# A change to a kernel

A Trainium2 kernel in Tile. Each change is traced through the code before it is run; then its result is given, and at the end why.

## The inputs

From the reference program:

~~~python
kernel_name = 'mk_decoder_postln_d1_seqx_r4_27f9b8'
~~~

The reference program's inputs, by name, type and shape:

~~~text
x: float32 [2, 1024, 256]
ctx_1024: float32 [2, 77, 256]
L0_attn_Wq: float32 [256, 1024]
L0_attn_Wk: float32 [256, 1024]
L0_attn_Wv: float32 [256, 1024]
L0_attn_Wo: float32 [1024, 256]
L0_attn_bo: float32 [256]
L0_xattn_w_q: float32 [256, 1024]
L0_xattn_w_k: float32 [256, 1024]
L0_xattn_w_v: float32 [256, 1024]
L0_xattn_w_o: float32 [1024, 256]
L0_ffn_w_r: float32 [256, 1]
L0_ffn_b_r: float32 [1]
L0_ffn_W1: float32 [256, 1024]
L0_ffn_b1: float32 [1024]
L0_ffn_W2: float32 [1024, 256]
L0_ffn_b2: float32 [256]
~~~

## The kernel

This version passes the check below. Parts that the changes do not touch are left out, as marked.

~~~python
from contextlib import ExitStack
import concourse.bass as bass
import concourse.tile as tile
from concourse import mybir
from concourse._compat import with_exitstack
from concourse.masks import make_causal_mask, make_identity, make_upper_triangular
F32 = mybir.dt.float32
U32 = mybir.dt.uint32
AF = mybir.ActivationFunctionType
ALU = mybir.AluOpType
AX = mybir.AxisListType
PSUM = bass.MemoryType.PSUM
DRAM = bass.MemoryType.DRAM
P, R32 = 128, 32
B, T, C = 2, 1024, 256
H, D = 16, 64
INNER = H * D
S = 77
FF = 1024
NT = T // P
NC = C // P
NP = INNER // P
NF = FF // P
NB = 512
KEEP = T // 2
SCALE = D**-0.5
EPS = 1e-5
MASKED = -1e30
# ... lines 29 to 52 left out
):
    nc = tc.nc
    V, A, G, TE = nc.vector, nc.scalar, nc.gpsimd, nc.tensor
    const = ctx.enter_context(tc.tile_pool(name="const", bufs=1))
    xpool = ctx.enter_context(tc.tile_pool(name="x", bufs=2))
    work = ctx.enter_context(tc.tile_pool(name="work", bufs=2))
    small = ctx.enter_context(tc.tile_pool(name="small", bufs=4))
    dram = ctx.enter_context(tc.tile_pool(name="dram", bufs=2, space=DRAM))
    turn = [0]
    def evacuate(dst, src):
        turn[0] ^= 1
        if turn[0]:
            V.tensor_copy(dst, src)
        else:
            A.copy(dst, src)
    ident = const.tile([P, P], F32)
    make_identity(nc, ident)
    causal = const.tile([P, P], F32)
    make_causal_mask(nc, causal, MASKED)
    neg_half = const.tile([P, 1], F32)
    G.memset(neg_half, -0.5)
    ones = const.tile([P, P], F32)
    G.memset(ones, 1.0)
    earlier = const.tile([P, P], F32)
    make_upper_triangular(nc, earlier, diag=False)
    place = const.tile([P, NT], F32)
    G.iota(place, [[P, NT]], 0, 1, allow_small_or_imprecise_dtypes=True)
    def transposed_tile(dst, src, i, pool):
        pt = pool.tile([P, NC, P], F32, tag="t", name="pt_x")
        for c in range(NC):
            TE.transpose(pt[:, c, :], src[:, i, c * P : (c + 1) * P], ident)
        evacuate(dst[:, :, i * P : (i + 1) * P], pt)
    def layernorm(dst, y):
        st = small.tile([P, 6], F32, tag="st", name="st")
        V.bn_stats(st, y)
        mv = small.tile([P, 2], F32, tag="mv", name="mv", bufs=8)
        V.bn_aggr(mv, st)
        ve = small.tile([P, 1], F32, tag="ve", name="ve", bufs=8)
        V.tensor_scalar(ve, mv[:, 1:2], EPS, None, ALU.add)
        rs = small.tile([P, 1], F32, tag="rs", name="rs", bufs=8)
        G.tensor_tensor(rs, ve, neg_half, ALU.pow)
        return lambda: V.tensor_scalar(dst, y, mv[:, 0:1], rs, ALU.subtract, ALU.mult)
    def project_tile(attn_t, cols, w, pool, tag):
        po = pool.tile([P, C], F32, tag=tag, name="po_proj")
        for c in range(NP):
            TE.matmul(po, attn_t[:, c, cols], w[:, c, :], start=(c == 0), stop=(c == NP - 1))
        return po
    bo = const.tile([P, C], F32)
    b2 = const.tile([P, C], F32)
    b_r = const.tile([P, 1], F32)
    b1 = const.tile([P, NF], F32)
    w_r = const.tile([P, C], F32)
    cx = const.tile([S, B, C], F32)
# ... lines 106 to 109 left out
    e1 = early.enter_context(tc.tile_pool(name="early1", bufs=1, side="right"))
    e2 = early.enter_context(tc.tile_pool(name="early2", bufs=2, side="right"))
    with (
        tc.tile_pool(name="self2", bufs=2) as s2,
        tc.tile_pool(name="self1", bufs=1) as s1,
        tc.tile_pool(name="ps_s", bufs=2, space=PSUM) as ps_s,
        tc.tile_pool(name="ring", bufs=4, space=PSUM) as ring,
    ):
        cx_t = e1.tile([P, NC, B, S], F32, name="cxT")
        cos = e1.tile([P, T], F32, tag="cos", name="cos")
        sin = e1.tile([P, T], F32, tag="sin", name="sin")
        fence = s1.tile([P, T], F32, name="fence")
        G.memset(fence[:, : T - P], 0.0)
        G.tensor_copy(fence[:, T - P :], causal)
        wo = s1.tile([P, NP, C], F32, name="wo")
        p_t = s1.tile([P, (NT + 1) * NT, P], F32, name="pT")
        attn_d = [dram.tile([NP, P, T], F32, tag="attn", name="attn_d") for _ in range(B)]
        x_ts = {}
        xs = [xpool.tile([P, NT, C + 1], F32, tag="x", name="x_0")]
        def load(t, src):
            return lambda: nc.sync.dma_start(t, src)
        def load_next(h):
            if h == 0:
                xs.append(xpool.tile([P, NT, C + 1], F32, tag="x", name="x_1"))
                G.iota(xs[1][:, :, C], [[P, NT]], T, 1, allow_small_or_imprecise_dtypes=True)
            t = slice(h * NT // 2, (h + 1) * NT // 2)
            nc.sync.dma_start(xs[1][:, t, :C], x[1].rearrange("(t p) c -> p t c", p=P)[:, t, :])
# ... lines 137 to 149 left out
        NH = NT // 2
        def turn_x(b, first, last, pool=None):
            for i in range(first, last, 2):
                if i % NH == 0:
                    x_ts[b, i // NH] = e1.tile([P, NC, NB], F32, tag="xT", name=f"xT_{b}", bufs=3)
                pt = ring.tile([P, NC, 2, P], F32, tag="t", name="pt_x")
# ... lines 156 to 169 left out
        after = mybir.DependencyInfo(mybir.DependencyClass.Sync, mybir.DependencyReason.DATA)
        def begin(dst, src):
            ins = nc.sync.dma_start(dst, src)
            if gate:
                tc.add_manual_dep(ins.ins, gate.pop().ins.name, after, reason="the outputs' instructions come first")
# ... lines 175 to 177 left out
        def split(first, last, most):
            n = 4 if most == 4 and left[0] >= 8 else 2
            if left[0] < n - 1 or last - first < n * P:
                return [slice(first, last)]
            left[0] -= n - 1
            step = -(-(last - first) // n // P) * P
            return [slice(m, min(m + step, last)) for m in range(first, last, step)]
        def fill(n):
            t = ring.tile([P, NB], F32, tag="t", name="unread")
            for _ in range(n):
                TE.matmul(t, ident, ident.unsqueeze(1).to_broadcast([P, NB // P, P]), start=True, stop=True)
        class Pair:
            def __init__(self, n):
                self.n, (self.b, self.hp) = n, keys[n]
                self.pp, self.raw, self.turned, self.p, self.spans = {}, {}, {}, {}, {}
                self.w = self.kq = self.v = self.out = None
            def weights(self):
                if self.w is not None:
                    return
                self.w = e2.tile([P, NC, 3, P], F32, tag="w", name="w_pair")
                cols = slice(self.hp * P, (self.hp + 1) * P)
                for i, w in enumerate((L0_attn_Wk, L0_attn_Wq, L0_attn_Wv)):
                    begin(self.w[:, :, i, :], w.rearrange("(c p) n -> p c n", p=P)[:, :, cols])
            def project(self, of, n):
                if self.kq is None:
                    self.kq = s2.tile([P, 2, T], F32, tag="kq", name="kq")
                pp = self.pp[of, n] = ring.tile([P, NB], F32, tag="t", name="pp_kq")
                for cols in split(0, NB, 4):
                    for c in range(NC):
                        TE.matmul(
                            pp[:, cols], self.w[:, c, "kq".index(of), :], x_ts[self.b, n][:, c, cols],
                            start=(c == 0), stop=(c == NC - 1),
                        )
            def evacuated(self, of, n):
                if n not in self.raw:
                    self.raw[n] = e2.tile([P, 2, NB], F32, tag="raw", name="raw")
                A.copy(self.raw[n][:, "kq".index(of), :], self.pp[of, n])
            def swap(self, n):
                self.turned[n] = e2.tile([P, 2, NB], F32, tag="turned", name="turned")
                src, dst = swapped(self.raw[n]), swapped(self.turned[n])
                for i in range(2):
                    begin(dst[:, i, :], src[:, 1 - i, :])
            def twice(self, table, n):
                return table[:, n * NB : (n + 1) * NB].unsqueeze(1).to_broadcast([P, 2, NB])
            def cosine(self, n, E=G):
                E.tensor_tensor(self.kq[:, :, n * NB : (n + 1) * NB], self.raw[n], self.twice(cos, n), ALU.mult)
            def sine(self, n, E=G):
                E.tensor_tensor(self.turned[n], self.turned[n], self.twice(sin, n), ALU.mult)
            def rotated(self, n, E=G):
                dst = self.kq[:, :, n * NB : (n + 1) * NB]
                E.tensor_tensor(dst, dst, self.turned[n], ALU.add)
            def values(self, n):
                pv = self.pp["v", n] = ring.tile([P, NT // 2, P], F32, tag="t", name="pp_v")
                for i in range(NT // 2):
                    toks = slice(i * P, (i + 1) * P)
                    for c in range(NC):
                        TE.matmul(
                            pv[:, i, :], x_ts[self.b, 2 * n // NT][:, c, toks], self.w[:, c, 2, :],
                            start=(c == 0), stop=(c == NC - 1),
                        )
            def kept(self, n):
                if self.v is None:
                    self.v = e1.tile([P, NT, P], F32, tag="v", name="v")
                    self.v_d = dram.tile([4, R32, NT * P], F32, tag="v", name="v_d")
                A.copy(self.v[:, n : n + NT // 2, :], self.pp["v", n])
            def spread(self):
                begin(self.v_d.rearrange("r k e -> (r k) e"), self.v.rearrange("p n d -> p (n d)"))
            def copies(self):
                self.v4 = s1.tile([P, K4, P], F32, tag="v4", name="v4")
                for r in range(4):
                    (nc.scalar, nc.sync)[r % 2].dma_start(
                        self.v4[r * R32 : (r + 1) * R32, :, :].rearrange("k (c n) d -> k c (n d)", c=4),
                        self.v_d.rearrange("c k e -> k c e"),
                    )
            def scores(self, g):
                if g == 0:
                    self.sums = small.tile([P, 2, NT], F32, tag="sums", name="sums")
                spans, at = [], 0
                self.ps = [ps_s.tile([P, T], F32, tag="s", name="ps_scores") for _ in range(2)]
                for t in groups[g]:
                    end = at + (t + 1) * P
                    spans.append((t, slice(at, end)))
                    m = at
                    while m < end:
                        e = min(m - m % NB + NB, end)
                        for cols in split(m, e, 2):
                            for j in range(2):
                                rows = slice(j * D, (j + 1) * D)
                                TE.matmul(
                                    self.ps[j][:, cols], self.kq[rows, 1, t * P : (t + 1) * P],
                                    self.kq[rows, 0, cols.start - at : cols.stop - at], start=True, stop=True,
                                )
                        m = e
                    at = end
                self.spans[g] = spans
            def least(self, g, j):
                p = self.p[g, j] = s2.tile([P, T], F32, tag="p", name="p", bufs=5)
                neg = self.p[g, j, 0] = small.tile([P, len(groups[g])], F32, tag="neg", name="neg", bufs=6)
                for i, (t, span) in enumerate(self.spans[g]):
                    V.tensor_tensor_reduce(
                        p[:, span], self.ps[j][:, span], fence[:, T - (t + 1) * P :],
                        -SCALE, -MASKED, ALU.add, ALU.min, neg[:, i : i + 1],
                    )
            def exponentials(self, g, j):
                p, neg = self.p[g, j], self.p[g, j, 0]
                for i, (t, span) in enumerate(self.spans[g]):
                    A.activation(
                        p[:, span], p[:, span], AF.Exp, bias=neg[:, i : i + 1], scale=-1.0,
                        accum_out=self.sums[:, j, t : t + 1],
                    )
            def turn(self, g, j):
                for t, span in self.spans[g]:
                    first = (t, NT * (t + 1))[j]
                    step = (NT, 1)[j]
                    V.transpose(
                        p_t[:, first : first + t * step + 1 : step, :],
                        self.p[g, j][:, span].rearrange("p (n k) -> p n k", k=P),
                    )
            def sums_row(self):
                self.pr = ring.tile([2 * NT, P], F32, tag="t", name="pr_sums")
                TE.transpose(self.pr, self.sums.rearrange("p j t -> p (j t)"), ident)
            def inverse(self):
                self.inv = small.tile([2 * NT, P], F32, tag="inv", name="inv", bufs=2)
                V.reciprocal(self.inv, self.pr)
            def flat(self):
                self.inv_d = dram.tile([2, NT * P], F32, tag="inv", name="inv_d")
                begin(self.inv_d.rearrange("j (t q) -> (j t) q", q=P), self.inv)
            def along(self):
                self.over = s1.tile([P, NT, P], F32, tag="over", name="over")
                for j in range(2):
                    begin(
                        self.over[j * D : (j + 1) * D, :, :].rearrange("p t q -> p (t q)"),
                        self.inv_d[j, :].partition_broadcast(D),
                    )
            def output(self, n):
                if n == 0:
                    self.po = [ring.tile([P, NT, R32], F32, tag="t", name="po_self") for _ in range(4)]
                for k in range(4):
                    for j in range(2):
                        first = (NT * n + n, NT * (n + 1) + n)[j]
                        step = (1, NT)[j]
                        last = first + (NT - 1 - n) * step + 1
                        for r in range(k if n == NT - 1 else 0, 4):
                            rows = slice(r * R32, (r + 1) * R32)
                            ins = TE.matmul(
                                self.po[r][j * D : (j + 1) * D, n:, :],
                                self.v4[rows, NT * k + n, j * D : (j + 1) * D],
                                p_t[rows, first:last:step, k * R32 : (k + 1) * R32],
                                start=(n == 0 and k == 0), stop=(n == NT - 1 and k == r),
                            )
                if n in (1, NT - 1) and self.n < len(keys) - 1:
                    gate[:] = [ins]
                elif n == NT - 1:
                    final[:] = [ins]
            def gathered(self, r):
                if self.out is None:
                    self.out = s2.tile([P, NT, P], F32, tag="out", name="out_pair")
                A.copy(self.out[:, :, r * R32 : (r + 1) * R32], self.po[r])
            def gathered_scaled(self, r):
                if self.out is None:
                    self.out = s2.tile([P, NT, P], F32, tag="out", name="out_pair")
                span = slice(r * R32, (r + 1) * R32)
                V.tensor_tensor(self.out[:, :, span], self.po[r], self.over[:, :, span], ALU.mult)
            def scaled(self):
                G.tensor_tensor(self.out, self.out, self.over, ALU.mult)
            def store(self):
                begin(
                    attn_d[self.b][self.hp], self.out.rearrange("p t q -> p (t q)")
                )
        class Closing:
            def __init__(self, b, i):
                self.b, self.i, self.y = b, i, None
            def load(self):
                i, n = self.i, 1
                if self.b == 0:
                    self.n, at = NP, s2.tile([P, NP, P], F32, tag="at", name="attnT")
                else:
# ... lines 355 to 358 left out
                    if n == 2:
                        at = s2.tile([P, 2, T], F32, tag="kq", name="attnT").rearrange("p i (c t) -> p (i c) t", t=2 * P)
                    else:
                        at = s2.tile([P, NP, P], F32, tag="at", name="attnT")
# ... lines 363 to 369 left out
            def project(self):
                self.xb = work.tile([P, C], F32, tag="xb", name="xb", bufs=6)
                G.tensor_tensor(self.xb, xs[self.b][:, self.i, :C], bo, ALU.add)
                if (self.b, self.i) == (0, NT - 1):
                    self.po = ps_s.tile([P, T], F32, tag="s", name="po_proj")[:, :C]
                else:
                    self.po = ring.tile([P, C], F32, tag="t", name="po_proj")
                for c in range(NP):
                    of = self.at[:, c, :] if c < self.n else pairs[c - NP].out[:, self.i, :]
                    TE.matmul(self.po, of, wo[:, c, :], start=(c == 0), stop=(c == NP - 1))
            def keep(self):
                self.y = work.tile([P, C], F32, tag="y", name="y", bufs=6)
                A.copy(self.y, self.po)
                self.po = self.y
            def norm(self):
                if self.y is None:
                    self.y = work.tile([P, C], F32, tag="y", name="y", bufs=6)
                V.tensor_tensor(self.y, self.po, self.xb, ALU.add)
                self.finish = layernorm(xs[self.b][:, self.i, :C], self.y)
# ... lines 389 to 480 left out
        def follow(text):
            for item in text.split():
                step = item.lstrip("0123456789")
                n = int(item[: -len(step)])
                fill(n) if step == "=" else do(n, step)
        half = INNER // 2
        wide, tall = {}, []
        def load_cross(n):
            if n == 0:
                wide["k"] = [e1.tile([P, NC, half], F32, tag="xT", name="w_k2", bufs=3) for _ in range(2)]
                wide["q"] = [e2.tile([P, NC, half], F32, tag="turned", name="w_q2") for _ in range(2)]
                todo = (("k", L0_xattn_w_k), ("q", L0_xattn_w_q))
            else:
                wide["v"] = [e2.tile([P, NC, half], F32, tag="raw", name="w_v2") for _ in range(2)]
                tall.extend(e1.tile([P, NP // 2, C], F32, tag=tag, name="w_o2") for tag in ("cos", "sin"))
# ... lines 496 to 504 left out
        def turn_context():
            pt = ps_s.tile([P, T], F32, tag="s", name="pt_cx")[:, : NC * B * S].rearrange("p (c b s) -> p c b s", c=NC, b=B)
            for b in range(B):
                for c in range(NC):
                    TE.transpose(pt[:, c, b, :], cx[:, b, c * P : (c + 1) * P], ident[:S, :S])
            A.copy(cx_t, pt)
        with tc.manual_schedule():
# ... lines 512 to 523 left out
            for period in range(-8, len(keys)):
                for step, further in steps:
# ... lines 526 to 535 left out
                    if (last - 2, "V7") in done:
                        break
                else:
                    continue
                break
            follow(ending)
        x1s = xs
    HS = H * S
    NK = -(-HS // P)
    def pool(name, bufs, **more):
        return ctx.enter_context(tc.tile_pool(name=name, bufs=bufs, reuse_waits="tile", **more))
    c1 = pool("cross1", 1)
    c2 = pool("cross2", 2)
    ps_x = pool("ps_x", 2, space=PSUM)
    ring = pool("ring2", 4, space=PSUM)
    wqk = c1.tile([P, NC, B, H, S], F32, name="wqk")
    packed = [c1.tile([P, NK, C], F32, name=f"packed_{b}") for b in range(B)]
    vo_d = dram.tile([B, HS, C], F32, tag="vo", name="vo_d", bufs=1)
    class Prepare:
        def __init__(self):
            self.held = ExitStack()
            self.pool = self.held.enter_context(tc.tile_pool(name="prepare", bufs=1, reuse_waits="tile"))
        def context(self, of, keep=evacuate):
            t = self.pool.tile([P, NP, B, S], F32, name=f"{of}T")
            for h2 in range(0, NP, 2):
                pk = ring.tile([P, 2, B, S], F32, tag="t", name=f"pp_{of}2")
                for i in range(2):
                    w, hp = wide[of], h2 + i
                    m = NP // len(w)
                    for c in range(NC):
                        TE.matmul(
                            pk[:, i, :, :].rearrange("p b s -> p (b s)"),
                            w[hp // m][:, c, hp % m * P : (hp % m + 1) * P],
# ... lines 569 to 573 left out
        def turn(self):
            self.wq_t = self.pool.tile([P, NP, C], F32, name="wqT")
            for h2 in range(0, NP, 2):
                pt = ring.tile([P, 2, C], F32, tag="t", name="pt_w")
                w = wide["q"][h2 * 2 // NP]
                for i in range(2):
                    hp = (h2 + i) % (NP // 2)
                    for c in range(NC):
                        TE.transpose(pt[:, i, c * P : (c + 1) * P], w[:, c, hp * P : (hp + 1) * P], ident)
                evacuate(self.wq_t[:, h2 : h2 + 2, :], pt)
        def fold_keys(self, k_t):
            for c in range(NC):
                for h0 in range(0, NP, 3):
                    n = min(3, NP - h0)
                    pa = ps_x.tile([P, 2, NB], F32, tag="sx", name="ps_wqk")
# ... lines 589 to 602 left out
        def fold_values(self, v_t, b, first=0, last=NP, keep=evacuate):
            if first == 0:
                self.vo = self.pool.tile([S, H, C], F32, name=f"vo_{b}")
            vo = self.vo
            heads = vo.rearrange("s (n j) c -> s n j c", j=2)
            for h0 in range(first, last, 2):
                pb = [ring.tile([S, 2, C], F32, tag="t", name="ps_vo") for _ in range(2)]
                for i in range(2):
                    for j in range(2):
                        rows = slice(j * D, (j + 1) * D)
                        n = h0 + i
                        TE.matmul(
                            pb[j][:, i, :], v_t[rows, n, b, :], tall[n * 2 // NP][rows, n % (NP // 2), :],
                            start=True, stop=True,
                        )
                for j in range(2):
                    keep(heads[:, h0 : h0 + 2, j, :], pb[j])
            if last < NP:
                return
            nc.sync.dma_start(vo_d[b].rearrange("(h s) c -> s h c", s=S), vo)
        def pack(self, b, h):
            full = HS // P
            a, e = (0, full // 2) if h == 0 else (full // 2, full)
            nc.sync.dma_start(packed[b][:, a:e, :], vo_d[b, a * P : e * P, :].rearrange("(k p) c -> p k c", p=P))
            if h == 0:
                return
            nc.sync.dma_start(packed[b][: HS - full * P, full, :], vo_d[b, full * P :, :])
    HH = H // 2
    Q = HH // 2
    NK2 = KEEP // P
    rows = out.rearrange("b t c -> (b t) c")
    sync = mybir.DependencyInfo(mybir.DependencyClass.Sync, mybir.DependencyReason.DATA)
    def disjoint(ins, group):
        tc.declare_no_dep(ins.ins, group=group, reason="other rows")
        tc.add_to_no_dep_group(group, ins.ins)
        return ins.ins
    class Router:
        def __init__(self, b):
            self.b, self.x2, self.scattered = b, x1s[b], []
            self.route = fp.tile([P, NT], F32, tag="route", name="route")
            self.count = fp.tile([P, NT], F32, tag="count", name="count")
            self.sums = [fp.tile([P, 4 + NT], F32, tag=f"sum{i}", name="sums") for i in range(4)]
            for t in self.sums:
                G.memset(t, 0.0)
            self.every = f1.tile([P, T], F32, tag="every", name="every")
            self.comp = dram.tile([T, C + 1], F32, tag="comp", name="comp")
        def weigh(self, i):
            dead = fp.tile([P, C], F32, tag="dead", name="dead")
            V.tensor_tensor_reduce(
                dead, self.x2[:, i, :C], w_r, 1.0, b_r, ALU.mult, ALU.add, self.route[:, i : i + 1]
            )
        def spread(self, first, last, copy=A.copy):
            for m in range(first, last, 4):
                e = min(m + 4, last)
                pt = ring.tile([P, 4, P], F32, tag="t", name="pt_r")
                for i in range(m, e):
                    TE.transpose(pt[:, i - m, :], self.route[:, i : i + 1].to_broadcast([P, P]), ident)
                copy(self.every[:, m * P : e * P], pt[:, : e - m, :].rearrange("p i n -> p (i n)"))
        def reach(self, i, first, last):
            dead = fp.tile([P, T], F32, tag="reach", name="reach")
            V.tensor_scalar(
                dead[:, : (last - first) * P], self.every[:, first * P : last * P], self.route[:, i : i + 1],
                self.count[:, i : i + 1] if first else 0.0, ALU.is_ge, ALU.add,
                accum_out=self.count[:, i : i + 1],
            )
        def select(self):
            s0, s1, s2, s3 = self.sums
            V.tensor_scalar(s0[:, 4:], self.count, KEEP - 0.5, None, ALU.is_lt)
            for src, dst, n in ((s0, s1, 1), (s1, s2, 2), (s2, s3, 4)):
                V.tensor_tensor(dst[:, 4:], src[:, 4:], src[:, 4 - n : 4 + NT - n], ALU.add)
        def slots(self):
            s0, s3 = self.sums[0], self.sums[3]
            pp = ring.tile([P, NT + 1], F32, tag="t", name="pp_slot")
            TE.matmul(pp, ones, s3[:, 3:], start=True, stop=False)
            TE.matmul(pp[:, :NT], earlier, s0[:, 4:], start=False, stop=True)
            self.above = fp.tile([P, NT + 1], F32, tag="above", name="above")
            V.tensor_copy(self.above, pp)
            ahead, number = self.above[:, :NT], self.above[:, NT : NT + 1]
            rest = fp.tile([P, NT], F32, tag="rest", name="rest")
            V.scalar_tensor_tensor(rest, place, number, ahead, ALU.add, ALU.subtract)
            less = fp.tile([P, NT], F32, tag="less", name="less")
            V.tensor_tensor(less, ahead, rest, ALU.subtract)
            V.tensor_tensor(less, less, s0[:, 4:], ALU.mult)
            self.slot = fp.tile([P, NT], U32, tag="slot", name="slot")
            V.tensor_tensor(self.slot, rest, less, ALU.add)
        def scatter(self, first, last, behind=None):
            for i in range(first, last):
                ins = G.indirect_dma_start(
                    self.comp[:, :], bass.IndirectOffsetOnAxis(ap=self.slot[:, i : i + 1], axis=0),
                    self.x2[:, i, :], None,
                )
                self.scattered.append(disjoint(ins, f"comp{self.b}"))
                if behind:
                    tc.add_manual_dep(ins.ins, behind.name, sync, reason="the weights of a tile come first")
        def load(self):
            self.left = fp.tile([P, NK2], U32, tag="left", name="left")
            V.tensor_scalar(self.left, place[:, :NK2], self.above[:, NT : NT + 1], None, ALU.is_ge)
            self.kept, self.rows = [], []
            for h in range(2):
                t = f1.tile([P, NK2, C + 1], F32, tag=f"kept{h}", name="kept")
                ins = nc.sync.dma_start(
                    t, self.comp[h * KEEP : (h + 1) * KEEP, :].rearrange("(j p) c -> p j c", p=P)
                )
                for of in self.scattered:
                    tc.add_manual_dep(ins.ins, of.name, sync, reason="all rows are there")
                self.kept.append(t)
        def ready(self):
            x2 = self.kept[0][:, :, :C]
            self.plus = fp.tile([P, NK2, C], F32, tag="plus", name="plus")
            V.tensor_tensor(self.plus, x2, b2.unsqueeze(1).to_broadcast([P, NK2, C]), ALU.add)
            self.double = fp.tile([P, NK2, C], F32, tag="double", name="double")
            V.tensor_tensor(self.double, x2, x2, ALU.add)
        def numbers(self):
            for t in self.kept:
                r = fp.tile([P, NK2], U32, tag="rows", name="rows", bufs=4)
                V.tensor_copy(r, t[:, :, C])
                self.rows.append(r)
        def write(self, h, j, z):
            ins = G.indirect_dma_start(
                rows, bass.IndirectOffsetOnAxis(ap=self.rows[h][:, j : j + 1], axis=0), z, None
            )
            disjoint(ins, "out")
        def turn(self):
            self.x_t = f1.tile([P, NC, KEEP], F32, tag="x2T", name="x2T")
            for j in range(0, NK2, 2):
                pt = ring.tile([P, NC, 2, P], F32, tag="t", name="pt_x")
                for i in range(2):
                    for c in range(NC):
                        TE.transpose(pt[:, c, i, :], self.kept[0][:, j + i, c * P : (c + 1) * P], ident)
                A.copy(self.x_t[:, :, j * P : (j + 2) * P], pt.rearrange("p c i q -> p c (i q)"))
        def hidden(self, f0, midst=None, when=2):
            if f0 == 0:
                self.h_t = f1.tile([P, NF, KEEP], F32, tag="h", name="hT")
            ph = ps_x.tile([P, 2, NB], F32, tag="sx", name="pp_h")
            for f in (f0, f0 + 1):
                for c in range(NC):
                    if midst and (f - f0) * NC + c == when:
                        midst()
                    TE.matmul(
                        ph[:, f - f0, :], w1[:, c, f * P : (f + 1) * P], self.x_t[:, c, :],
                        start=(c == 0), stop=(c == NC - 1),
                    )
            for f in (f0, f0 + 1):
                A.activation(self.h_t[:, f, :], ph[:, f - f0, :], AF.Gelu, bias=b1[:, f : f + 1])
        def layer(self, j):
            po = ring.tile([P, C], F32, tag="t", name="po_ffn")
            for f in range(NF):
                TE.matmul(
                    po, self.h_t[:, f, j * P : (j + 1) * P], w2[:, f, :], start=(f == 0), stop=(f == NF - 1)
                )
            y = fp.tile([P, C], F32, tag="yf", name="y", bufs=5)
            V.tensor_tensor(y, po, self.plus[:, j, :], ALU.add)
            V.copy_predicated(y, self.left[:, j : j + 1].to_broadcast([P, C]), self.double[:, j, :])
            return self.finish(0, j, y)
        def finish(self, h, j, y):
            last = layernorm(y, y)
            def write():
                last()
                self.write(h, j, y)
            return write
        def skipped(self, j):
            x2 = self.kept[1][:, j, :C]
            y = fp.tile([P, C], F32, tag="yf", name="y", bufs=5)
            V.tensor_tensor(y, x2, x2, ALU.add)
            return self.finish(1, j, y)
    e_all = c1.tile([P, 2, NK * P], F32, name="e_all")
    G.memset(e_all[:, :, HS:], 0.0)
    class Tile_:
        def __init__(self, b, i):
            self.b, self.i = b, i
            self.x1 = x1s[b][:, i, :C]
            self.ps = {}
            self.whole = e_all[:, i % 2, :]
            self.e = self.whole[:, :HS].rearrange("p (h s) -> p h s", s=S)
        def turn(self):
            self.x_t = c2.tile([P, NC, P], F32, tag="x1T", name="x1T", bufs=3)
            pt = ring.tile([P, NC, P], F32, tag="t", name="pt_x")
            for c in range(NC):
                TE.transpose(pt[:, c, :], self.x1[:, c * P : (c + 1) * P], ident)
            return lambda copy=A.copy: copy(self.x_t, pt)
        def scores(self, hh):
            ps = self.ps[hh] = ps_x.tile([P, 2, NB], F32, tag="sx", name="ps_cross")
            for g in range(2):
                h = hh * HH + g * Q
                for c in range(NC):
                    TE.matmul(
                        ps[:, g, : Q * S], self.x_t[:, c, :],
                        wqk[:, c, self.b, h : h + Q, :].rearrange("p h s -> p (h s)"),
                        start=(c == 0), stop=(c == NC - 1),
                    )
        def split(self, hh):
            return self.ps[hh][:, :, : Q * S].rearrange("p g (h s) -> p g h s", h=Q)
        def most(self, hh):
            self.top = small.tile([P, 2, Q], F32, tag="top2", name="top2")
            V.tensor_reduce(self.top, self.split(hh), AX.X, ALU.max, negate=True)
        def exponentials(self, hh):
            sums = self.sums = small.tile([P, HH], F32, tag="sums2", name="sums2")
            sc, top = self.split(hh), self.top
            for h in range(HH):
                g, q = divmod(h, Q)
                A.activation(
                    self.e[:, hh * HH + h, :], sc[:, g, q, :], AF.Exp, bias=top[:, g, q : q + 1],
                    accum_out=sums[:, h : h + 1],
                )
            inv = small.tile([P, HH], F32, tag="inv2", name="inv2")
            def weights():
                V.reciprocal(inv, sums)
                e = self.e[:, hh * HH : (hh + 1) * HH, :]
                self.ready = G.tensor_tensor(e, e, inv.unsqueeze(2).to_broadcast([P, HH, S]), ALU.mult).ins
            return weights
        def blocks(self):
            part = c2.tile([P, 4, NK * R32], F32, tag="part", name="part")
            V.transpose(
                part.rearrange("p c (k q) -> p c k q", q=R32), self.whole.rearrange("p (k q c) -> p c k q", q=R32, c=4)
            )
            part_d = dram.tile([P, 4, NK * R32], F32, tag="part", name="part_d")
            nc.sync.dma_start(part_d, part)
            self.p_t = c2.tile([P, NK, P], F32, tag="pT2", name="pT2")
            def fetch():
                for g in range(4):
                    rows = slice(g * R32, (g + 1) * R32)
                    nc.sync.dma_start(
                        self.p_t[:, :, rows], part_d[rows, :, :].rearrange("j c (k q) -> (j c) k q", q=R32)
                    )
            return fetch
        def transposes(self):
            self.p_t = c2.tile([P, NK, P], F32, tag="pT2", name="pT2")
            for m in range(0, NK, 4):
                n = min(4, NK - m)
                pt = ring.tile([P, 4, P], F32, tag="t", name="pt_p2")
                for k in range(m, m + n):
                    TE.transpose(pt[:, k - m, :], self.whole[:, k * P : (k + 1) * P], ident)
                A.copy(self.p_t[:, m : m + n, :], pt[:, :n, :])
        def output(self, midst=None, when=NK // 2):
            po = ring.tile([P, C], F32, tag="t", name="po_cross")
            for k in range(NK):
                if midst and k == when:
                    midst()
                w = min(P, HS - k * P)
                TE.matmul(po, self.p_t[:w, k, :], packed[self.b][:w, k, :], start=(k == 0), stop=(k == NK - 1))
            y = work.tile([P, C], F32, tag="y", name="y", bufs=6)
            def norm():
                V.tensor_tensor(y, po, self.x1, ALU.add)
                last = layernorm(self.x1, y)
                def close():
                    last()
                    routers[self.b].weigh(self.i)
                return close
            return norm
    tiles = [Tile_(b, i) for b in range(B) for i in range(NT)]
    def reaches(r, tiles_, first, last):
        for i in tiles_:
            r.reach(i, first, last)
    with tc.manual_schedule(engines={TE.engine, V.engine, A.engine, nc.sync.engine}):
        first = Prepare()
# ... lines 858 to 862 left out
        def most(t, between=lambda: None):
            held = []
            for hh in range(2):
                t.most(hh)
                if hh == 0:
                    between()
                held.append(t.exponentials(hh))
            return held
        tiles[0].scores(0)
        tiles[0].scores(1)
        held = most(tiles[0])
        v_t = first.context("v", V.tensor_copy)
        for f in held:
            f()
        first.fold_values(v_t, 0, 0, NP // 2)
        fetch = tiles[0].blocks()
        first.fold_values(v_t, 0, NP // 2, NP)
        fetch()
        first.pack(0, 0)
        first.pack(0, 1)
        tiles[1].scores(0)
        tiles[1].scores(1)
        held = most(tiles[1])
        first.fold_values(v_t, 1, 0, NP // 2, V.tensor_copy)
        for f in held:
            f()
        tiles[2].scores(0)
        kept = [t.turn() for t in tiles[3:5]]
        tiles[2].scores(1)
        tiles[2].most(0)
        tiles[1].blocks()()
        for keep in kept:
            keep(V.tensor_copy)
        held = [tiles[2].exponentials(0)]
        tiles[2].most(1)
        held.append(tiles[2].exponentials(1))
        first.fold_values(v_t, 1, NP // 2, NP - 2, V.tensor_copy)
        tiles[3].scores(0)
        first.fold_values(v_t, 1, NP - 2, NP, V.tensor_copy)
        tiles[3].scores(1)
        for f in held:
            f()
# ... lines 905 to 909 left out
        routers = [Router(b) for b in range(B)]
        r0, r1 = routers
        ahead = {
            6: lambda: r0.spread(0, 4), 8: lambda: r0.spread(4, 6), 9: lambda: r0.spread(6, 7),
            10: lambda: r0.spread(7, NT), 14: lambda: r1.spread(0, 4),
        }
        counts = {
            6: lambda: reaches(r0, (0, 1, 2), 0, 4), 7: lambda: r0.reach(3, 0, 4),
            8: lambda: (reaches(r0, range(4), 4, 6), r0.reach(4, 0, 6)),
            9: lambda: (r0.reach(5, 0, 6), reaches(r0, range(6), 6, 7)),
            10: lambda: (reaches(r0, range(6), 7, NT), r0.reach(6, 0, NT)),
            11: lambda: (r0.reach(7, 0, NT), r0.select()), 12: r0.slots,
            14: lambda: reaches(r1, range(4), 0, 4),
        }
        at_end = {
            12: lambda: r0.scatter(0, 4, tiles[13].ready), 13: lambda: r0.scatter(4, NT, tiles[14].ready), 14: r0.load,
        }
        w1 = wpool.tile([P, NC, INNER], F32, name="w_1")
        w2 = wpool.tile([P, NP, C], F32, name="w_2")
# ... lines 929 to 931 left out
        bulk = {
            5: lambda: nc.sync.dma_start(w1[:, 0, :], wide1[:, 0, :]), 6: lambda: nc.sync.dma_start(w1[:, 1, :], wide1[:, 1, :]),
            7: lambda: nc.sync.dma_start(w2[:, :m, :], tall2[:, :m, :]), 8: lambda: nc.sync.dma_start(w2[:, m:, :], tall2[:, m:, :]),
        }
        for s in range(2, B * NT - 1):
            t = tiles[s + 1]
            for hh in range(2 if s > 2 else 0):
                t.scores(hh)
            t.most(0)
            held = [t.exponentials(0)]
            ahead.get(s, none)()
            tiles[s].blocks()()
# ... lines 944 to 946 left out
            held[0]()
            norm = tiles[s - 2].output()
            if s + 3 < B * NT:
                tiles[s + 3].turn()()
            close = norm()
            held[1]()
            close()
            at_end.get(s, none)()
            if s in (3, 4):
                first.pack(1, s - 3)
            elif s in bulk:
                bulk[s]()
        close = tiles[-3].output()()
        tiles[-1].transposes()
        close()
        norm = tiles[-2].output(lambda: (r1.spread(4, 6), reaches(r1, range(4), 4, 6)), 4)
        close = norm()
        close()
        reaches(r1, (4, 5), 0, 6)
        r0.turn()
        norm = tiles[-1].output(lambda: (r1.spread(6, 7), reaches(r1, range(6), 6, 7)), NK - 2)
        close = norm()
        r1.reach(6, 0, 7)
        close()
        r0.hidden(0)
        def last_counts():
            r1.spread(7, NT, V.tensor_copy)
            reaches(r1, range(7), 7, NT)
            r1.reach(7, 0, NT)
            r1.select()
        r0.hidden(2, last_counts, 1)
        r0.hidden(4, r1.slots, 3)
        r0.hidden(6)
        r1.scatter(0, NT)
        r0.numbers()
        r0.ready()
        for f in [r0.skipped(j) for j in range(NK2)]:
            f()
        late = [r0.layer(j) for j in range(NK2)]
        r1.load()
        r1.turn()
        for f in late:
            f()
        r1.numbers()
        r1.ready()
        for f in [r1.skipped(j) for j in range(NK2)]:
            f()
        for f0 in range(0, NF, 2):
# ... lines 995 to 997 left out
_INS = [
# ... lines 999 to 1002 left out
def _rope_tables():
    import numpy as np
    inv_freq = np.float32(1.0) / np.float32(10000.0) ** (np.arange(0, D, 2, dtype=np.float32) / np.float32(D))
    ang = np.arange(T, dtype=np.float32)[:, None] * inv_freq[None, :].astype(np.float32)
    cos = np.repeat(np.cos(ang).T, 2, axis=0)
    sin = np.repeat(np.sin(ang).T, 2, axis=0)
    sin[0::2] *= -1
    two = lambda a: np.ascontiguousarray(np.concatenate([a, a]).astype(np.float32))
    return {"rope_cos": two(cos), "rope_sin": two(sin)}
def kernel(**inputs):
# ... lines 1013 to 1018 left out
    for name, a in given.items():
        arrays[f"in_{name}_dram"] = a
        args.append(nc.dram_tensor(f"in_{name}_dram", a.shape, mybir.dt.from_np(a.dtype), kind="ExternalInput").ap())
    args.append(nc.dram_tensor("out_0_dram", (B, T, C), F32, kind="ExternalOutput").ap())
# ... lines 1023 to 1027 left out
~~~

## The check

Each version is built for the chip and then run in the instruction-level simulator with its race detector on. The run must end, and the outputs must be finite and agree with the reference within bounds. A version can fail by a data race, a semaphore race, a deadlock, NaN or inf, wrong values, a read of memory that it has not written, or a refusal by the build. The simulator fills memory that was never written with NaN and refuses most reads of bytes that still belong to an earlier tile. Tile gives a tile its slot at its first write; tiles of one tag take their slots in the order in which the code first writes them, while other ready work may be reordered; a deadlock over slots is found when the kernel is built.

## Change 1, to the kernel above

~~~diff
--- before.py
+++ after.py
@@ -550,7 +550,9 @@
     ring = pool("ring2", 4, space=PSUM)
     wqk = c1.tile([P, NC, B, H, S], F32, name="wqk")
     packed = [c1.tile([P, NK, C], F32, name=f"packed_{b}") for b in range(B)]
-    vo_d = dram.tile([B, HS, C], F32, tag="vo", name="vo_d", bufs=1)
+    for t in packed:
+        G.memset(t[:, NK - 1, :], 0.0)
+    vo_d = dram.tile([B, NK * P, C], F32, tag="vo", name="vo_d", bufs=1)
     class Prepare:
         def __init__(self):
             self.held = ExitStack()
@@ -619,14 +621,22 @@
                     keep(heads[:, h0 : h0 + 2, j, :], pb[j])
             if last < NP:
                 return
-            nc.sync.dma_start(vo_d[b].rearrange("(h s) c -> s h c", s=S), vo)
-        def pack(self, b, h):
+            nc.sync.dma_start(vo_d[b, :HS, :].rearrange("(h s) c -> s h c", s=S), vo)
+        def pack(self, b, cs):
             full = HS // P
-            a, e = (0, full // 2) if h == 0 else (full // 2, full)
-            nc.sync.dma_start(packed[b][:, a:e, :], vo_d[b, a * P : e * P, :].rearrange("(k p) c -> p k c", p=P))
-            if h == 0:
-                return
-            nc.sync.dma_start(packed[b][: HS - full * P, full, :], vo_d[b, full * P :, :])
+            by = vo_d[b].rearrange("(k c j) e -> c j k e", c=4, j=R32)
+            for c in cs:
+                n = max(0, min(R32, HS - full * P - c * R32))
+                e = NK if n == R32 else full
+                nc.sync.dma_start(packed[b][c::4, :e, :], by[c, :, :e, :])
+                if 0 < n < R32:
+                    nc.sync.dma_start(packed[b][c : c + 4 * n : 4, full, :], by[c, :n, full, :])
+    def pack_plain(b, h):
+        full = HS // P
+        if h == 0:
+            nc.sync.dma_start(packed[0][:, :full, :], vo_d[b, : full * P, :].rearrange("(k p) c -> p k c", p=P))
+        else:
+            nc.sync.dma_start(packed[0][: HS - full * P, full, :], vo_d[b, full * P : HS, :])
     HH = H // 2
     Q = HH // 2
     NK2 = KEEP // P
@@ -724,12 +734,12 @@
             disjoint(ins, "out")
         def turn(self):
             self.x_t = f1.tile([P, NC, KEEP], F32, tag="x2T", name="x2T")
-            for j in range(0, NK2, 2):
-                pt = ring.tile([P, NC, 2, P], F32, tag="t", name="pt_x")
+            pt = ps_x.tile([P, 2, NB], F32, tag="sx", name="pt_kept").rearrange("p h (c i q) -> p h c i q", c=NC, q=P)
+            for h in range(2):
                 for i in range(2):
                     for c in range(NC):
-                        TE.transpose(pt[:, c, i, :], self.kept[0][:, j + i, c * P : (c + 1) * P], ident)
-                A.copy(self.x_t[:, :, j * P : (j + 2) * P], pt.rearrange("p c i q -> p c (i q)"))
+                        TE.transpose(pt[:, h, c, i, :], self.kept[0][:, 2 * h + i, c * P : (c + 1) * P], ident)
+                A.copy(self.x_t[:, :, h * 2 * P : (h + 1) * 2 * P], pt[:, h, :, :, :].rearrange("p c i q -> p c (i q)"))
         def hidden(self, f0, midst=None, when=2):
             if f0 == 0:
                 self.h_t = f1.tile([P, NF, KEEP], F32, tag="h", name="hT")
@@ -771,7 +781,7 @@
         def __init__(self, b, i):
             self.b, self.i = b, i
             self.x1 = x1s[b][:, i, :C]
-            self.ps = {}
+            self.ps, self.plain = {}, False
             self.whole = e_all[:, i % 2, :]
             self.e = self.whole[:, :HS].rearrange("p (h s) -> p h s", s=S)
         def turn(self):
@@ -813,19 +823,20 @@
         def blocks(self):
             part = c2.tile([P, 4, NK * R32], F32, tag="part", name="part")
             V.transpose(
-                part.rearrange("p c (k q) -> p c k q", q=R32), self.whole.rearrange("p (k q c) -> p c k q", q=R32, c=4)
+                part.rearrange("p c (k q) -> p k c q", q=R32), self.whole.rearrange("p (k c j) -> p k c j", c=4, j=R32)
             )
             part_d = dram.tile([P, 4, NK * R32], F32, tag="part", name="part_d")
-            nc.sync.dma_start(part_d, part)
             self.p_t = c2.tile([P, NK, P], F32, tag="pT2", name="pT2")
-            def fetch():
+            def move(A):
+                A.dma_start(part_d, part)
                 for g in range(4):
                     rows = slice(g * R32, (g + 1) * R32)
                     nc.sync.dma_start(
                         self.p_t[:, :, rows], part_d[rows, :, :].rearrange("j c (k q) -> (j c) k q", q=R32)
                     )
-            return fetch
+            return move
         def transposes(self):
+            self.plain = True
             self.p_t = c2.tile([P, NK, P], F32, tag="pT2", name="pT2")
             for m in range(0, NK, 4):
                 n = min(4, NK - m)
@@ -838,8 +849,9 @@
             for k in range(NK):
                 if midst and k == when:
                     midst()
-                w = min(P, HS - k * P)
-                TE.matmul(po, self.p_t[:w, k, :], packed[self.b][:w, k, :], start=(k == 0), stop=(k == NK - 1))
+                w = min(P, HS - k * P) if self.plain else P
+                of = packed[0 if self.plain else self.b]
+                TE.matmul(po, self.p_t[:w, k, :], of[:w, k, :], start=(k == 0), stop=(k == NK - 1))
             y = work.tile([P, C], F32, tag="y", name="y", bufs=6)
             def norm():
                 V.tensor_tensor(y, po, self.x1, ALU.add)
@@ -875,11 +887,10 @@
         for f in held:
             f()
         first.fold_values(v_t, 0, 0, NP // 2)
-        fetch = tiles[0].blocks()
+        move = tiles[0].blocks()
         first.fold_values(v_t, 0, NP // 2, NP)
-        fetch()
-        first.pack(0, 0)
-        first.pack(0, 1)
+        move(nc.scalar)
+        first.pack(0, range(4))
         tiles[1].scores(0)
         tiles[1].scores(1)
         held = most(tiles[1])
@@ -890,10 +901,11 @@
         kept = [t.turn() for t in tiles[3:5]]
         tiles[2].scores(1)
         tiles[2].most(0)
-        tiles[1].blocks()()
         for keep in kept:
             keep(V.tensor_copy)
+        move = tiles[1].blocks()
         held = [tiles[2].exponentials(0)]
+        move(nc.scalar)
         tiles[2].most(1)
         held.append(tiles[2].exponentials(1))
         first.fold_values(v_t, 1, NP // 2, NP - 2, V.tensor_copy)
@@ -910,15 +922,12 @@
         routers = [Router(b) for b in range(B)]
         r0, r1 = routers
         ahead = {
-            6: lambda: r0.spread(0, 4), 8: lambda: r0.spread(4, 6), 9: lambda: r0.spread(6, 7),
-            10: lambda: r0.spread(7, NT), 14: lambda: r1.spread(0, 4),
+            6: lambda: r0.spread(0, 4), 8: lambda: r0.spread(4, 6), 10: lambda: r0.spread(6, NT), 14: lambda: r1.spread(0, 4),
         }
         counts = {
-            6: lambda: reaches(r0, (0, 1, 2), 0, 4), 7: lambda: r0.reach(3, 0, 4),
-            8: lambda: (reaches(r0, range(4), 4, 6), r0.reach(4, 0, 6)),
-            9: lambda: (r0.reach(5, 0, 6), reaches(r0, range(6), 6, 7)),
-            10: lambda: (reaches(r0, range(6), 7, NT), r0.reach(6, 0, NT)),
-            11: lambda: (r0.reach(7, 0, NT), r0.select()), 12: r0.slots,
+            6: lambda: reaches(r0, (0, 1), 0, 4), 7: lambda: reaches(r0, (2, 3), 0, 4),
+            8: lambda: reaches(r0, range(4), 4, 6), 9: lambda: reaches(r0, (4, 5), 0, 6),
+            10: lambda: reaches(r0, range(6), 6, NT), 11: lambda: (reaches(r0, (6, 7), 0, NT), r0.select()), 12: r0.slots,
             14: lambda: reaches(r1, range(4), 0, 4),
         }
         at_end = {
@@ -940,7 +949,7 @@
             t.most(0)
             held = [t.exponentials(0)]
             ahead.get(s, none)()
-            tiles[s].blocks()()
+            tiles[s].blocks()(nc.scalar)
             t.most(1)
             held.append(t.exponentials(1))
             counts.get(s, none)()
@@ -953,13 +962,15 @@
             close()
             at_end.get(s, none)()
             if s in (3, 4):
-                first.pack(1, s - 3)
+                first.pack(1, (range(2), range(2, 4))[s - 3])
+            elif s in (10, 11):
+                pack_plain(1, s - 10)
             elif s in bulk:
                 bulk[s]()
         close = tiles[-3].output()()
         tiles[-1].transposes()
         close()
-        norm = tiles[-2].output(lambda: (r1.spread(4, 6), reaches(r1, range(4), 4, 6)), 4)
+        norm = tiles[-2].output(lambda: (r1.spread(4, 6), reaches(r1, range(4), 4, 6)), 7)
         close = norm()
         close()
         reaches(r1, (4, 5), 0, 6)
@@ -974,7 +985,7 @@
             reaches(r1, range(7), 7, NT)
             r1.reach(7, 0, NT)
             r1.select()
-        r0.hidden(2, last_counts, 1)
+        r0.hidden(2, last_counts)
         r0.hidden(4, r1.slots, 3)
         r0.hidden(6)
         r1.scatter(0, NT)
~~~

### Trace

1. The diff, hunk by hunk.
- `packed` gets a memset of block `NK - 1`; `vo_d` grows to `NK * P` rows.
- `pack` takes a list `cs` and writes every fourth partition of `packed[b]`; new `pack_plain` writes `packed[0]` from `vo_d[b]`.
- `Router.turn` uses one "sx" PSUM tile (two banks) in place of two "t" tiles.
- `Tile_` gains `plain`; `blocks` permutes columns differently and returns `move(A)`, which stores `part_d` on the given queue and then fetches.
- `output` contracts all 128 rows in block 9, or uses `packed[0]` when `plain`.
- The prologue, the main loop, `ahead`, `counts` and two `when` values are rescheduled.

2. Numbers: HS = 16·77 = 1232, NK = 10, full = 9, and HS − 9·128 = 80. The padded `vo_d` has 1280 rows, and "(k c j) e -> c j k e" with c=4, j=32 divides it as 10·4·32.

3. Do the new permutations of `blocks` and `pack` agree? Both transpose views have shape [128, 10, 4, 32], so each 32×32 block gives part[32g+j, c, 32k+q] = whole[32g+q, 128k+32c+j]. The fetch "j c (k q) -> (j c) k q" puts that in p_t row 4j+c, block k, column 32g+q. In `pack`, `packed[b][c::4, :e, :]` takes `by[c, :, :e, :]`, so row c+4j of block k holds vo row 128k+32c+j. For j=5, c=2, k=3 both sides name row 453. The contraction pairs the same (head, context) index.

4. Does block 9 read unwritten rows?
- c=0: n = min(32, 80) = 32, e = 10, vo rows up to 1183.
- c=1: n = min(32, 48) = 32, e = 10, rows up to 1215.
- c=2: n = 16, e = 9, then `packed[b][2:66:4, 9, :]` takes `by[2, :16, 9, :]`, rows 1216 to 1231.
- c=3: n = max(0, −16) = 0, e = 9, no tail.

Nothing at or above row 1232 is read, although only `vo_d[b, :HS, :]` is written. The packed rows left over in block 9 (c=2 with j≥16, and c=3) hold zeros from `G.memset(t[:, NK - 1, :], 0.0)`. The matching p_t rows come from `e_all[:, :, HS:]`, also set to zero, so `w = P` adds 0·0 and no NaN.

5. Is the partition stride legal? The packed destination is a DMA operand whose dim 0 steps four rows; later dims stay inside the partition row. The Trainium skill's DMA page says the DGE takes the partition from dim 0 only, and this pattern keeps to that. The one-row step rule concerns compute engines, and the matmul reads `of[:w, k, :]` with step one.

6. Memset against packing DMAs: these overlap in block 9 on GpSimd and the SP queue. Both are ordinary accesses of a Tile tile, so the write-after-write is tracked; `disjoint` is not applied here. The memset is also the tiles' first write, so slots come from `c1` as with `e_all`.

7. Is `packed[0]` overwritten while still needed? In the loop, iteration s runs `tiles[s - 2].output()`. Tile 7, the last of batch 0, runs at s=9; `pack_plain(1, 0)` follows at s=10 and `(1, 1)` at s=11, with the write-after-read on the matmuls tracked. Batch 1 tiles 8 to 14 have `plain` False and read `packed[1]`. Only tile 15 calls `transposes`, sets `plain`, and reads `packed[0]` with natural row order and w = 80 in block 9, which `packed[0][: HS - full * P, full, :]` fills from `vo_d[b, full * P : HS, :]`. `packed[1]` is filled at s=3 (c=0,1) and s=4 (c=2,3), before tile 8's output at s=10. The elif chain keeps 10 and 11 apart from `bulk` (5 to 8).

8. The ACT queue now holds the `part_d` store. Could it hang? At iteration s the ACT order is exponentials(0) of tile s+1, the spread copy if any, the store waiting for the Vector transpose of tile s, then exponentials(1). That transpose needs the weights of tile s, issued by `held[1]()` in iteration s−1, whose inputs are exponentials already earlier on ACT. The "part" slot (2 buffers) waits for the store of s−2, which lies in an earlier iteration. The fetch needs the p_t slot of tile s−2, freed by `tiles[s - 2].output()` later in iteration s. That blocks only the SP queue, since fetches stay on `nc.sync`, and tile s−2's output needs the earlier fetch. TensorE at that point needs neither the waiting fetch nor anything behind it on SP. No cycle closes.

9. Prologue: tile 0's transpose precedes the second half of `fold_values` on Vector; the store follows that half's ACT evacuations. None of those evacuations needs p_t. Tile 1: the Vector order becomes most(0), two `keep` copies, transpose, most(1); ACT runs `tiles[2].exponentials(0)` then the store. Tile 1's weights were emitted by the preceding `for f in held`. Tile 2 writes half 0 of `e_all`, tile 1's transpose reads half 1. Every `fetch` call site is gone, replaced by `move`.

10. `Router.turn`: [P, 2, 512] views as p h c i q with c=2, q=128, i=2. Transposes for h=0 fill bank 0 and are copied to columns 0–255 of `x_t`; h=1 uses the other bank for 256–511. The source index `2 * h + i` covers 0 to 3. A copy of bank 0 beside TensorE writes to bank 1 is clean. "sx" has two slots: before r0.turn both of tile 15's score tiles were consumed by its exponentials at s=14, and before r1.turn all of r0's `hidden` tiles have their Gelu issued. PSUM stays at 2·2 + 4 = 8 banks.

11. Counts: tiles 0–3 close at s=2–5, so spread(0,4) at s=6 has its routes. spread(4,6) at s=8 needs s=6,7; spread(6,8) at s=10 needs s=8,9. Coverage: rows 0–3 get 0–4, 4–6, 6–8; rows 4,5 get 0–6 then 6–8; rows 6,7 get 0–8 at s=11, immediately before `select`. Each row starts with first=0 and ends complete. The order matches what `count` chaining expects.

12. The `when` moves: k==7 lies within 10 blocks, and route 13 was closed by `close()` before it. In `hidden(2, last_counts)`, position 2 falls at the start of the second f group; `r1.slots` still comes in hidden(4). The midst matmuls go to ring banks, not the open accumulation's bank.

13. Forecast: no fault was traced. The riskiest new access is the full 128-row read of block 9, closed by `G.memset(t[:, NK - 1, :], 0.0)` together with the c=0..3 row counts. Remaining doubt lies in the builder's treatment of stepped partition slices and in unprinted lines around 905–946. The version should pass.

Verdict before the run: it passes the check (chance of passing: 86 in 100).

### Result

The version passed the check.

## Why change 1 passed

A near version was refused by the build:

~~~text
AssertionError: matmul: the stationary operand (lhsT) lowers to [[2560, 128], [1, 32], [32, 4]], which must be a [K, M] pattern with exactly one free dimension (got 3 dims including the partition dim); slice or rearrange lhsT so its free dims merge (the compiler back end: "RHS AP can only have one free dimension")
  line 1025, in kernel: decoder_layer(tc, *args)
  line 961, in decoder_layer: tiles[-1].transposes()
  line 839, in transposes: TE.transpose(pt[:, k - m, :], of, ident)
~~~

From that version to this one:

~~~diff
--- before.py
+++ after.py
@@ -632,4 +632,10 @@
                 if 0 < n < R32:
                     nc.sync.dma_start(packed[b][c : c + 4 * n : 4, full, :], by[c, :n, full, :])
+    def pack_plain(b, h):
+        full = HS // P
+        if h == 0:
+            nc.sync.dma_start(packed[0][:, :full, :], vo_d[b, : full * P, :].rearrange("(k p) c -> p k c", p=P))
+        else:
+            nc.sync.dma_start(packed[0][: HS - full * P, full, :], vo_d[b, full * P : HS, :])
     HH = H // 2
     Q = HH // 2
@@ -776,5 +782,5 @@
             self.b, self.i = b, i
             self.x1 = x1s[b][:, i, :C]
-            self.ps = {}
+            self.ps, self.plain = {}, False
             self.whole = e_all[:, i % 2, :]
             self.e = self.whole[:, :HS].rearrange("p (h s) -> p h s", s=S)
@@ -831,4 +837,5 @@
             return move
         def transposes(self):
+            self.plain = True
             self.p_t = c2.tile([P, NK, P], F32, tag="pT2", name="pT2")
             for m in range(0, NK, 4):
@@ -836,6 +843,5 @@
                 pt = ring.tile([P, 4, P], F32, tag="t", name="pt_p2")
                 for k in range(m, m + n):
-                    of = self.whole[:, k * P : (k + 1) * P].rearrange("p (c j) -> p j c", c=4)
-                    TE.transpose(pt[:, k - m, :], of, ident)
+                    TE.transpose(pt[:, k - m, :], self.whole[:, k * P : (k + 1) * P], ident)
                 A.copy(self.p_t[:, m : m + n, :], pt[:, :n, :])
         def output(self, midst=None, when=NK // 2):
@@ -844,5 +850,7 @@
                 if midst and k == when:
                     midst()
-                TE.matmul(po, self.p_t[:, k, :], packed[self.b][:, k, :], start=(k == 0), stop=(k == NK - 1))
+                w = min(P, HS - k * P) if self.plain else P
+                of = packed[0 if self.plain else self.b]
+                TE.matmul(po, self.p_t[:w, k, :], of[:w, k, :], start=(k == 0), stop=(k == NK - 1))
             y = work.tile([P, C], F32, tag="y", name="y", bufs=6)
             def norm():
@@ -956,4 +964,6 @@
             if s in (3, 4):
                 first.pack(1, (range(2), range(2, 4))[s - 3])
+            elif s in (10, 11):
+                pack_plain(1, s - 10)
             elif s in bulk:
                 bulk[s]()
~~~

The riskiest place is the last tile. `packed[1]` now holds row 128k+32c+j at partition 4j+c, matching `blocks`, but `tiles[-1].transposes()` makes `p_t` on TensorE in plain column order.

The near version permuted inside the transpose: `rearrange("p (c j) -> p j c", c=4)`. The message prints that operand as `[[2560, 128], [1, 32], [32, 4]]`. Step 1 outer over 32 and step 32 inner over 4 do not merge into one free dimension, and the message requires exactly one. The build stopped there. The rule comes from the message.

The passing version hands over the contiguous slice `self.whole[:, k * P : (k + 1) * P]`, so plain order must be met elsewhere. `pack_plain` reloads `vo_d[1]` in plain order into `packed[0]` at s = 10 and 11, after tile 7, its last batch-0 reader, was issued at s = 9. `of = packed[0 if self.plain else self.b]` selects that copy for tile 15 only, with `w` = 80 in block 9. By the code, plain `p_t` against `packed[1]` would pair wrong rows; not run.

For the other tiles, block 9 contracts all 128 rows. The memsets of `packed` and `e_all` make the extra rows 0·0.

On a chip. No chip run of this version is shown, and a pass in the simulator leaves that open.

The trace in hindsight. The forecast was right. Step 7 decided it: tile 7 outputs at s=9, `pack_plain` follows at 10 and 11, and only tile 15 sets `plain`. Steps 3 and 4 recount correctly: row 453, and 32, 32, 16 and 0 rows in block 9. The trace did not test the transpose operand's free dimensions, which the passing line leaves contiguous. The pass settles its doubt that the builder accepts `packed[b][c::4, :e, :]`, and that the unprinted lines around 905–946 break nothing in the simulator. No step's verdict rested on a left-out line.

To carry over. When a contraction index is permuted for one producer of a matmul operand, check every other producer of it, and whether that producer's operand can carry the permutation as a single free dimension or needs a second copy in plain order.
